# A change to a kernel

A Trainium2 kernel in raw Bass. Each change is traced through the code before it is run; then its result is given, and at the end why.

## The inputs

From the reference program:

~~~python
kernel_name = 'mk_perceiver_d1_seqx_r4_75c85e'
~~~

The reference program's inputs, by name, type and shape:

~~~text
x: float32 [2, 64, 256]
ctx_1024: float32 [2, 1024, 256]
L0_xattn_Wq: float32 [256, 256]
L0_xattn_Wk: float32 [256, 256]
L0_xattn_Wv: float32 [256, 256]
L0_xattn_gru_wih: float32 [768, 256]
L0_xattn_gru_whh: float32 [768, 256]
L0_xattn_gru_bih: float32 [768]
L0_xattn_gru_bhh: float32 [768]
L0_xattn_slot_norm_w: float32 [256]
L0_xattn_input_norm_w: float32 [256]
L0_ffn_Wg: float32 [256, 8]
L0_ffn_bg: float32 [8]
L0_ffn_W1: float32 [8, 256, 1024]
L0_ffn_b1: float32 [8, 1024]
L0_ffn_W2: float32 [8, 1024, 256]
L0_ffn_b2: float32 [8, 256]
L0_ffn_gamma: float32 [256]
L0_ffn_beta: float32 [256]
~~~

## The kernel

This version passes the check below.

~~~python
from contextlib import ExitStack
import concourse.bass as bass
from concourse import mybir
F32 = mybir.dt.float32
U32 = mybir.dt.uint32
ALU = mybir.AluOpType
ACT = mybir.ActivationFunctionType
AX_X = mybir.AxisListType.X
P = 128
PI = 3.1415927410125732
class Steps:
    def __init__(self, sem):
        self.sem, self.base, self.local, self.turn, self.per_turn = sem, 0, 0, None, 0
    def after(self, instruction):
        instruction.then_inc(self.sem, 1)
        self.local += 1
        return self.local
    def count(self, local):
        if self.turn is None:
            return self.base + local
        return self.turn * self.per_turn + (self.base + local)
    def enter(self, turn, per_turn):
        self.base, self.local, self.turn, self.per_turn = self.base + self.local, 0, turn, per_turn
    def leave(self, turns):
        assert self.local == self.per_turn, (self.local, self.per_turn)
        self.base, self.local, self.turn = self.base + turns * self.per_turn, 0, None
def perceiver_layer(nc, x, ctx, attn_w, gru_w, expert_w, cols, rows, b2, out):
    B, M, D = ctx.shape
    T = x.shape[0]
    K = T // B
    C = D // P
    E = expert_w.shape[0]
    MT = M // P
    FC = (expert_w.shape[2] // (2 * C)) // P
    FF = FC * P
    G = 3 * C
    TURNS = 3
    HEADS = 16
    DK = D // HEADS
    RMS_EPS, SUM_EPS, LN_EPS, GATE_EPS = 1e-6, 1e-6, 1e-5, 1e-8
    SCALE = float(D) ** -0.5
    assert T == P and B == 2 and C == 2
    W_SLOT, W_IN = 0, C
    B_IH = 2 * C
    B_HH = B_IH + G
    B1 = B_HH + G
    WG = B1 + E * FC
    NCOLS = WG + C * E
    R_IN, R_BG, R_GAMMA, R_BETA = 0, D, D + E, 2 * D + E
    NROWS = 3 * D + E
    assert cols.shape[1] == NCOLS and rows.shape[1] == NROWS
    with ExitStack() as stack:
        def sb(name, shape, dt=F32):
            return stack.enter_context(nc.sbuf_tensor(name, shape, dt))
        def sem(name):
            return stack.enter_context(nc.semaphore(name))
        bank = [None] * 8
        scores_ps = stack.enter_context(nc.psum_tensor("scores_ps", [P, MT, B, T], F32))
        gates_ps = stack.enter_context(nc.psum_tensor("gates_ps", [P, 4 * C, T], F32))
        for i in range(4):
            bank[i] = scores_ps[:, i * MT // 4:(i + 1) * MT // 4, :, :].rearrange("p t b k -> p (t b k)")
        for i in range(2):
            bank[4 + i] = gates_ps[:, i * 2 * C:(i + 1) * 2 * C, :].rearrange("p g k -> p (g k)")
        for i in (6, 7):
            bank[i] = stack.enter_context(nc.psum_tensor(f"bank{i}", [P, 512], F32))[:, :]
        def inside(area):
            at = [0]
            def place(shape):
                n = 1
                for k in shape[1:]:
                    n *= k
                assert at[0] + n <= area.shape[1]
                view = area[:, at[0]:at[0] + n]
                at[0] += n
                if len(shape) == 3:
                    view = view.rearrange("p (a b) -> p a b", a=shape[1])
                return view
            return place
        w1w2 = sb("w1w2", [P, E, 2 * C * FF])
        ctx_n = sb("ctx_n", [P, B, MT, D + 1])
        ctx_t = sb("ctx_t", [P, C, B * M])
        aw = sb("aw", [P, 3, C, D])
        gw = sb("gw", [P, 2, C, G * P])
        w_qk = sb("w_qk", [P, C, D])
        w_vi = sb("w_vi", [P, C, G * P])
        colv = sb("colv", [P, NCOLS])
        rowv = sb("rowv", [P, NROWS])
        b2s = sb("b2s", [E, D])
        xs = sb("xs", [P, D])
        xn = sb("xn", [P, D])
        ident = sb("ident", [P, P])
        ones = sb("ones", [P, P])
        same_batch = sb("same_batch", [P, P])
        same_slot = sb("same_slot", [P, P])
        slots = sb("slots", [P, C, T])
        attn = sb("attn", [P, MT, B, K])
        neg_max = sb("neg_max", [P, MT, B])
        den = sb("den", [P, MT, B])
        loop_tile = inside(aw[:, :, :, :].rearrange("p w c d -> p (w c d)"))
        sq = loop_tile([P, C, T])
        q_t = loop_tile([P, C, T])
        rz = loop_tile([P, 2 * C, T])
        hh = loop_tile([P, C, T])
        half_slots = loop_tile([P, C, T])
        rh = sb("rh", [P, C, T])
        nn = sb("nn", [P, C, T])
        u_n = sb("u_n", [P, D])
        u_t = sb("u_t", [P, C, T])
        rms = sb("rms", [P, T])
        rrms = sb("rrms", [P, T])
        c_inv = sb("c_inv", [P, 1])
        b_rz = sb("b_rz", [P, 2 * C])
        b_hn = sb("b_hn", [P, C])
        ms = sb("ms", [P, B, MT])
        rms_ctx = sb("rms_ctx", [P, B, MT])
        r_ctx = sb("r_ctx", [P, B, MT])
        st6 = sb("st6", [P, 6])
        mv = sb("mv", [P, 2])
        dev = sb("dev", [P, 1])
        eps = sb("eps", [P, 3])
        rstd = sb("rstd", [P, 1])
        later = inside(ctx_t[:, :, :].rearrange("p c m -> p (c m)"))
        x1 = later([P, D])
        red = later([P, DK])
        mean_h = later([P, 1])
        m_t = sb("m_t", [DK, P])
        ang = later([P, P])
        mixw = later([P, P])
        row_sum = sb("row_sum", [P, 1])
        row_inv = sb("row_inv", [P, 1])
        x2 = later([P, D])
        xf_t = later([P, C, T])
        gl = later([P, E])
        g8 = later([P, 8])
        gneg = later([P, 1])
        gsum = later([P, 1])
        ginv = later([P, 1])
        gtop = later([P, 8])
        gix = sb("gix", [P, 8], U32)
        gixf = later([P, 8])
        iota = sb("iota", [P, E])
        pick = later([P, 2, E])
        cw = later([P, E])
        cw_t = sb("cw_t", [E, P])
        h_t = later([P, 4, T])
        acc = later([P, D])
        fin = later([P, D])
        x_in, cols_in, rows_in, b2_in = sem("x_in"), sem("cols_in"), sem("rows_in"), sem("b2_in")
        aw_in, wih_in, whh_in = sem("aw_in"), sem("wih_in"), sem("whh_in")
        ctx_in = [[sem(f"ctx_in{b}_{h}") for h in range(2)] for b in range(B)]
        expert_in = [sem(f"expert_in{e}") for e in range(E)]
        out_done = sem("out_done")
        pool_step, consts_ready = sem("pool_step"), sem("consts_ready")
        vec_step = sem("vec_step")
        ln_ready = sem("ln_ready")
        eps_ready = sem("eps_ready")
        var_ready = sem("var_ready")
        dev_ready = sem("dev_ready")
        x1n_ready = sem("x1n_ready")
        ctx_sq = sem("ctx_sq")
        ctx_sq_vec = sem("ctx_sq_vec")
        ctx_rms = sem("ctx_rms")
        r_ready = sem("r_ready")
        ctx_n_act, ctx_n_vec = sem("ctx_n_act"), sem("ctx_n_vec")
        pair_t = sem("pair_t")
        pair_act, pair_vec = sem("pair_act"), sem("pair_vec")
        x_t = sem("x_t")
        w_qk_done, w_vi_done = sem("w_qk_done"), sem("w_vi_done")
        w_qk_out = sem("w_qk_out")
        w_vi_vec, w_vi_act = sem("w_vi_vec"), sem("w_vi_act")
        slots_ready = sem("slots_ready")
        sq_ready = sem("sq_ready")
        ssq_ready = sem("ssq_ready")
        rms_ready = sem("rms_ready")
        q_raw = sem("q_raw")
        gh_ready = sem("gh_ready")
        q_ready = sem("q_ready")
        scores_ready = sem("scores_ready")
        max_ready = sem("max_ready")
        exp_ready = sem("exp_ready")
        attn_ready = sem("attn_ready")
        u_raw = sem("u_raw")
        u_n_ready = sem("u_n_ready")
        u_turned = sem("u_turned")
        u_ready = sem("u_ready")
        r_done, z_done = sem("r_done"), sem("z_done")
        xn_done = sem("xn_done")
        r_gate = sem("r_gate")
        z_gate = sem("z_gate")
        n_pre = sem("n_pre")
        n_ready = sem("n_ready")
        slots_back = sem("slots_back")
        red_ready, m_raw, m_ready, ang_raw = sem("red_ready"), sem("m_raw"), sem("m_ready"), sem("ang_raw")
        ang_ready, sin_ready, sin2_ready, mix_exp, mix_ready = (
            sem("ang_ready"), sem("sin_ready"), sem("sin2_ready"), sem("mix_exp"), sem("mix_ready"))
        mixed = sem("mixed")
        xf_ready = sem("xf_ready")
        gate_raw, gate_ready, gate_exp, cw_ready, cw_turned, cw_t_ready, bias2 = (
            sem("gate_raw"), sem("gate_ready"), sem("gate_exp"), sem("cw_ready"), sem("cw_turned"),
            sem("cw_t_ready"), sem("bias2"))
        hidden, gelu_done, down_done, y_ready, y_folded = (
            sem("hidden"), sem("gelu_done"), sem("down_done"), sem("y_ready"), sem("y_folded"))
        fin_ready = sem("fin_ready")
        r_ps = bank[6][:, 0:C * T].rearrange("p (c k) -> p c k", c=C)
        q_ps = bank[6][:, C * T:2 * C * T].rearrange("p (c k) -> p c k", c=C)
        z_ps = gates_ps[:, 0:C, :]
        hn_ps = gates_ps[:, 2 * C:3 * C, :]
        xn_ps = [gates_ps[:, 3 * C, :], q_ps[:, 0, :]]
        u_ps = bank[7][:, 0:D + 1]
        ut_ps = [bank[3 - c][:, 0:T] for c in range(C)]
        ssq_ps = bank[7][:, 512 - T:512]
        GROUPS = 4
        GT = MT // GROUPS
        def group(tile, g):
            return tile[:, g * GT:(g + 1) * GT]
        def own_scores(g):
            v = group(scores_ps, g).rearrange("p t b (h k) -> p t (b h) k", h=B)
            return v[:, :, 0:B * B:B + 1, :]
        pair_banks = [4, 5, 7]
        PAIRS = B * MT // 2
        def context_tile(b, t):
            return ctx_n[:, b, t, 0:D].rearrange("p (c m) -> p c m", c=C)
        def squares_at(b, t):
            o = (b * MT + t) * P
            return ctx_t[:, :, o:o + P]
        def pair_act_count(j):
            return j // 2 + 1
        def pair_vec_count(j):
            return (j + 1) // 2
        block = stack.enter_context(nc.Block())
        @block.sync
        def _(sp):
            sp.dma_start(xs[:, :], x[:, :]).then_inc(x_in, 16)
            sp.dma_start(colv[:, :], cols[:, :]).then_inc(cols_in, 16)
            sp.dma_start(aw[:, :, :, :], attn_w[:, :, :, :]).then_inc(aw_in, 16)
            def load_context(b):
                src = ctx[b].rearrange("(p t) d -> p t d", t=MT)
                for h in range(2):
                    part = slice(h * MT // 2, (h + 1) * MT // 2)
                    sp.dma_start(ctx_n[:, b, part, 0:D], src[:, part, :]).then_inc(ctx_in[b][h], 16)
            load_context(0)
            sp.dma_start(gw[:, 0, :, :], gru_w[:, 0, :, :]).then_inc(wih_in, 16)
            load_context(1)
            sp.dma_start(gw[:, 1, :, :], gru_w[:, 1, :, :]).then_inc(whh_in, 16)
            sp.dma_start(rowv[:, :], rows.to_broadcast([P, NROWS])).then_inc(rows_in, 16)
            sp.dma_start(b2s[:, :], b2[:, :]).then_inc(b2_in, 16)
            for e in range(E):
                sp.dma_start(w1w2[:, e, :], expert_w[e]).then_inc(expert_in[e], 16)
            sp.wait_ge(fin_ready, 1)
            sp.dma_start(out[:, :], fin[:, :]).then_inc(out_done, 16)
            sp.wait_ge(out_done, 16)
        @block.gpsimd
        def _(pool):
            def diagonal(m, base):
                return pool.affine_select(out=m[:, :], in_=m[:, :], compare_op=ALU.not_equal, fill=1.0,
                                          base=base, pattern=[[-1, P]], channel_multiplier=1)
            pool.memset(eps[:, 0:1], RMS_EPS).then_inc(eps_ready, 1)
            pool.memset(eps[:, 1:2], LN_EPS).then_inc(eps_ready, 1)
            pool.memset(eps[:, 2:3], SUM_EPS / P).then_inc(eps_ready, 1)
            pool.memset(ident[:, :], 0.0).then_inc(pool_step, 1)
            pool.wait_ge(pool_step, 1)
            diagonal(ident, 0).then_inc(consts_ready, 1)
            pool.memset(ones[:, :], 1.0).then_inc(consts_ready, 1)
            pool.memset(ctx_n[:, :, :, D:D + 1], 1.0).then_inc(consts_ready, 1)
            pool.memset(same_batch[:, :], 0.0).then_inc(pool_step, 1)
            pool.memset(same_slot[:, :], 0.0).then_inc(pool_step, 1)
            pool.wait_ge(pool_step, 3)
            for b in range(B):
                pool.memset(same_batch[b * K:(b + 1) * K, b * K:(b + 1) * K], 1.0).then_inc(consts_ready, 1)
            pool.wait_ge(consts_ready, 3 + B)
            for i, base in enumerate((0, K, -K)):
                diagonal(same_slot, base).then_inc(pool_step, 1)
                pool.wait_ge(pool_step, 4 + i)
            pool.iota(iota[:, :], pattern=[[1, E]], base=0, channel_multiplier=0,
                      allow_small_or_imprecise_dtypes=True).then_inc(consts_ready, 1)
        CONSTS = 3 + B + 1
        @block.scalar
        def _(act):
            def context_squares(b):
                for t in range(1, MT, 2):
                    act.wait_ge(ctx_in[b][t * 2 // MT], 16)
                    last = act.activation(squares_at(b, t), context_tile(b, t), ACT.Square,
                                          accum_out=ms[:, b, t:t + 1])
                last.then_inc(ctx_sq, 1)
            def context_scale(b):
                act.wait_ge(ctx_sq, b + 1)
                act.wait_ge(ctx_sq_vec, b + 1)
                act.activation(rms_ctx[:, b, :], ms[:, b, :], ACT.Sqrt, scale=1.0 / D, bias=eps[:, 0:1])\
                   .then_inc(ctx_rms, 1)
                act.wait_ge(r_ready, b + 1)
                for t in range(1, MT, 2):
                    act.activation(ctx_n[:, b, t, 0:D], ctx_n[:, b, t, 0:D], ACT.Copy,
                                   scale=r_ctx[:, b, t:t + 1]).then_inc(ctx_n_act, 1)
            def copy_pairs(b):
                for j in range(b * MT // 2, (b + 1) * MT // 2, 2):
                    act.wait_ge(pair_t, j + 1)
                    src = bank[pair_banks[j % 3]].rearrange("p (c m) -> p c m", c=C)
                    act.activation(ctx_t[:, :, j * 2 * P:(j + 1) * 2 * P], src, ACT.Copy).then_inc(pair_act, 1)
            def deviation(n):
                act.wait_ge(var_ready, n)
                act.activation(dev[:, :], mv[:, 1:2], ACT.Sqrt, bias=eps[:, 1:2]).then_inc(dev_ready, 1)
            act.wait_ge(eps_ready, 3)
            deviation(1)
            context_squares(0)
            context_scale(0)
            context_squares(1)
            copy_pairs(0)
            context_scale(1)
            copy_pairs(1)
            act.wait_ge(w_vi_done, 1)
            act.wait_ge(cols_in, 16)
            act.activation(w_vi[:, 0, :], scores_ps[:, 0:3, :, :].rearrange("p t b k -> p (t b k)"),
                           ACT.Copy, scale=colv[:, W_IN:W_IN + 1]).then_inc(w_vi_act, 1)
            with act.Fori(0, TURNS) as turn:
                act.wait_ge(ssq_ready, turn + 1)
                act.activation(rms[:, :], ssq_ps, ACT.Sqrt, scale=1.0 / D, bias=eps[:, 0:1]).then_inc(rms_ready, 1)
                for g in range(GROUPS):
                    act.wait_ge(max_ready, turn * GROUPS + (g + 1))
                    for t in range(g * GT, (g + 1) * GT):
                        for b in range(B):
                            last = act.activation(attn[:, t, b, :], scores_ps[:, t, b, b * K:(b + 1) * K], ACT.Exp,
                                                  bias=neg_max[:, t, b:b + 1], accum_out=den[:, t, b:b + 1])
                        last.then_inc(exp_ready, 1)
                act.wait_ge(r_done, turn + 1)
                for c in range(C):
                    last = act.activation(rz[:, c, :], r_ps[:, c, :], ACT.Tanh, scale=0.5, bias=b_rz[:, c:c + 1])
                last.then_inc(r_gate, 1)
                act.wait_ge(z_done, turn + 1)
                for c in range(C):
                    act.activation(rz[:, C + c, :], z_ps[:, c, :], ACT.Tanh, scale=0.5,
                                   bias=b_rz[:, C + c:C + c + 1]).then_inc(z_gate, 1)
                for c in range(C):
                    act.wait_ge(n_pre, turn * C + (c + 1))
                    act.activation(nn[:, c, :], nn[:, c, :], ACT.Tanh,
                                   bias=colv[:, B_IH + 2 * C + c:B_IH + 2 * C + c + 1]).then_inc(n_ready, 1)
            deviation(2)
            act.wait_ge(ang_ready, 1)
            act.activation(ang[:, :], ang[:, :], ACT.Sin, scale=0.5).then_inc(sin_ready, 1)
            act.wait_ge(sin2_ready, 1)
            act.activation(mixw[:, :], mixw[:, :], ACT.Exp).then_inc(mix_exp, 1)
            deviation(3)
            act.wait_ge(gate_ready, 1)
            act.activation(gl[:, :], gl[:, :], ACT.Exp, bias=gneg[:, 0:1], accum_out=gsum[:, 0:1])\
               .then_inc(gate_exp, 1)
            for n in range(E * FC):
                act.wait_ge(hidden, n + 1)
                if n >= 4:
                    act.wait_ge(down_done, n - 3)
                act.activation(h_t[:, n % 4, :], bank[n % 4][:, 0:T], ACT.Gelu,
                               bias=colv[:, B1 + n:B1 + n + 1]).then_inc(gelu_done, 1)
            deviation(4)
        @block.tensor
        def _(pe):
            pe.wait_ge(eps_ready, 3)
            pe.wait_ge(consts_ready, 3)
            pe.wait_ge(ln_ready, 1)
            for c in range(C):
                last = pe.transpose(q_ps[:, c, :], xn[:, c * P:(c + 1) * P], ident[:, :])
            last.then_inc(x_t, 1)
            pe.wait_ge(aw_in, 16)
            for i in range(C):
                for c in range(C):
                    last = pe.matmul(bank[3][:, i * D:(i + 1) * D], aw[:, 0, c, i * P:(i + 1) * P],
                                     aw[:, 1, c, :], start=(c == 0), stop=(c == C - 1))
            last.then_inc(w_qk_done, 1)
            def turn_pair(j):
                b, t = divmod(2 * j, MT)
                pe.wait_ge(ctx_n_vec, b * MT // 2 + t // 2 + 1)
                pe.wait_ge(ctx_n_act, b * MT // 2 + t // 2 + 1)
                if j >= 3:
                    if (j - 3) % 2:
                        pe.wait_ge(pair_vec, pair_vec_count(j - 3))
                    else:
                        pe.wait_ge(pair_act, pair_act_count(j - 3))
                for c in range(C):
                    for k in range(2):
                        o = (2 * c + k) * P
                        last = pe.transpose(bank[pair_banks[j % 3]][:, o:o + P],
                                            ctx_n[:, b, t + k, c * P:(c + 1) * P], ident[:, :])
                last.then_inc(pair_t, 1)
            def combine(i):
                for g0, g1 in ((0, 2 * C), (2 * C, G)) if i == 0 else ((0, C), (C, G)):
                    at = (i * G + g0) * P
                    dst = bank[at // 512][:, at % 512:at % 512 + (g1 - g0) * P]
                    for c in range(C):
                        last = pe.matmul(dst, aw[:, 2, c, i * P:(i + 1) * P], gw[:, 0, c, g0 * P:g1 * P],
                                         start=(c == 0), stop=(c == C - 1))
                last.then_inc(w_vi_done, 1)
            pe.wait_ge(wih_in, 16)
            combine(0)
            for j in range(PAIRS // 2):
                turn_pair(j)
            combine(1)
            for j in range(PAIRS // 2, PAIRS):
                turn_pair(j)
            pe.wait_ge(whh_in, 16)
            with pe.Fori(0, TURNS) as turn:
                def hidden_gate(gate, dst, c):
                    for i in range(C):
                        g = gate * C + i
                        last = pe.matmul(dst[:, i, :], gw[:, 1, c, g * P:(g + 1) * P], slots[:, c, :],
                                         start=(i == 0 and c == 0), stop=False, skip_group_check=True)
                    return last
                for c in range(C):
                    pe.wait_ge(slots_ready, turn * C + (c + 1))
                    hidden_gate(0, r_ps, c)
                pe.wait_ge(w_qk_out, 1)
                for i in range(C):
                    for c in range(C):
                        last = pe.matmul(q_ps[:, i, :], w_qk[:, c, i * P:(i + 1) * P], slots[:, c, :],
                                         start=False, stop=(c == C - 1), skip_group_check=True)
                last.then_inc(q_raw, 1)
                pe.wait_ge(pair_act, PAIRS // 2)
                pe.wait_ge(pair_vec, PAIRS // 2)
                pe.wait_ge(sq_ready, turn + 1)
                for c in range(C):
                    last = pe.matmul(ssq_ps, ones[:, :], sq[:, c, :], start=(c == 0), stop=(c == C - 1))
                last.then_inc(ssq_ready, 1)
                for c in range(C):
                    last = hidden_gate(2, hn_ps, c)
                last.then_inc(gh_ready, 1)
                for c in range(C):
                    hidden_gate(1, z_ps, c)
                pe.wait_ge(w_vi_act, 1)
                pe.wait_ge(w_vi_vec, 1)
                pe.wait_ge(q_ready, turn + 1)
                for g in range(GROUPS):
                    for t in range(g * GT, (g + 1) * GT):
                        for b in range(B):
                            for c in range(C):
                                o = (b * MT + t) * P
                                last = pe.matmul(scores_ps[:, t, b, :], ctx_t[:, c, o:o + P], q_t[:, c, :],
                                                 start=(c == 0), stop=(c == C - 1))
                    last.then_inc(scores_ready, 1)
                for t in range(MT):
                    pe.wait_ge(attn_ready, turn * MT + (t + 1))
                    for b in range(B):
                        last = pe.matmul(u_ps[b * K:(b + 1) * K, :], attn[:, t, b, :], ctx_n[:, b, t, :],
                                         start=(t == 0), stop=(t == MT - 1), skip_group_check=True)
                    if t == 0:
                        pe.matmul(u_ps[:, D:D + 1], ones[:, :], eps[:, 2:3], start=False, stop=False,
                                  skip_group_check=True)
                last.then_inc(u_raw, 1)
                for c in range(C):
                    pe.wait_ge(u_n_ready, turn * C + (c + 1))
                    pe.transpose(ut_ps[c], u_n[:, c * P:(c + 1) * P], ident[:, :]).then_inc(u_turned, 1)
                def input_gate(i, dst, c, **flags):
                    return pe.matmul(dst, w_vi[:, c, i * P:(i + 1) * P], u_t[:, c, :],
                                     stop=(c == C - 1), skip_group_check=True, **flags)
                for c in range(C):
                    pe.wait_ge(u_ready, turn * C + (c + 1))
                    for i in range(C):
                        last = input_gate(i, r_ps[:, i, :], c, start=False)
                last.then_inc(r_done, 1)
                for i in range(C):
                    for c in range(C):
                        last = input_gate(C + i, z_ps[:, i, :], c, start=False)
                last.then_inc(z_done, 1)
                for i in range(C):
                    if i == 1:
                        pe.wait_ge(r_gate, turn + 1)
                    for c in range(C):
                        last = input_gate(2 * C + i, xn_ps[i], c, start=(i == 1 and c == 0))
                    last.then_inc(xn_done, 1)
            pe.wait_ge(slots_ready, (TURNS + 1) * C)
            for c in range(C):
                last = pe.transpose(bank[6][:, c * P:(c + 1) * P], slots[:, c, :], ident[:, :])
            last.then_inc(slots_back, 1)
            pe.wait_ge(consts_ready, CONSTS)
            pe.wait_ge(red_ready, 1)
            pe.matmul(bank[7][0:DK, 0:P], red[:, :], same_slot[:, :], start=True, stop=True).then_inc(m_raw, 1)
            pe.wait_ge(m_ready, 1)
            pe.matmul(bank[7][:, P:2 * P], m_t[:, :], m_t[:, :], start=True, stop=True).then_inc(ang_raw, 1)
            pe.wait_ge(x1n_ready, 1)
            pe.wait_ge(mix_ready, 1)
            pe.matmul(bank[6][:, 0:D], mixw[:, :], xn[:, :], start=True, stop=True).then_inc(mixed, 1)
            pe.wait_ge(ln_ready, 2)
            for c in range(C):
                last = pe.transpose(bank[7][:, c * T:(c + 1) * T], xn[:, c * P:(c + 1) * P], ident[:, :])
            last.then_inc(x_t, 1)
            pe.wait_ge(xf_ready, 1)
            for c in range(C):
                last = pe.matmul(bank[6][:, 0:E], xf_t[:, c, :], colv[:, WG + c * E:WG + (c + 1) * E],
                                 start=(c == 0), stop=(c == C - 1))
            last.then_inc(gate_raw, 1)
            def up(n):
                e, f = divmod(n, FC)
                if f == 0:
                    pe.wait_ge(expert_in[e], 16)
                if n >= 4:
                    pe.wait_ge(gelu_done, n - 3)
                for c in range(C):
                    last = pe.matmul(bank[n % 4][:, 0:T], w1w2[:, e, c * FF + f * P:c * FF + (f + 1) * P],
                                     xf_t[:, c, :], start=(c == 0), stop=(c == C - 1))
                last.then_inc(hidden, 1)
            def down(n):
                e, f = divmod(n, FC)
                pe.wait_ge(gelu_done, n + 1)
                if f == 0 and e >= 2:
                    pe.wait_ge(y_folded, e - 1)
                o = C * FF + f * D
                last = pe.matmul(bank[4 + e % 2][:, 0:D], h_t[:, n % 4, :], w1w2[:, e, o:o + D],
                                 start=(f == 0), stop=(f == FC - 1))
                last.then_inc(down_done, 1)
            LAG = 2
            for n in range(E * FC + LAG):
                if n < E * FC:
                    up(n)
                if n >= LAG:
                    down(n - LAG)
                if n == 6:
                    pe.wait_ge(cw_ready, 1)
                    pe.transpose(bank[7][0:E, 256:256 + P], cw[:, :], ident[:, :]).then_inc(cw_turned, 1)
                if n == 8:
                    pe.wait_ge(cw_t_ready, 1)
                    pe.wait_ge(b2_in, 16)
                    pe.matmul(bank[6][:, 256:256 + D], cw_t[:, :], b2s[:, :], start=True, stop=True)\
                      .then_inc(bias2, 1)
        @block.vector
        def _(dve):
            steps = Steps(vec_step)
            def step(instruction):
                dve.wait_ge(vec_step, steps.count(steps.after(instruction)))
            def layernorm_stats(src):
                step(dve.bn_stats(st6[:, :], src))
                dve.bn_aggr(mv[:, :], st6[:, :]).then_inc(var_ready, 1)
            def layernorm_scale(n):
                dve.wait_ge(dev_ready, n)
                step(dve.reciprocal(rstd[:, :], dev[:, :]))
            def layernorm(dst, src):
                return dve.tensor_scalar(dst, src, mv[:, 0:1], rstd[:, 0:1], ALU.subtract, ALU.mult)
            dve.wait_ge(x_in, 16)
            layernorm_stats(xs[:, :])
            layernorm_scale(1)
            layernorm(xn[:, :], xs[:, :]).then_inc(ln_ready, 1)
            dve.wait_ge(cols_in, 16)
            step(dve.tensor_tensor(b_rz[:, :], colv[:, B_IH:B_IH + 2 * C], colv[:, B_HH:B_HH + 2 * C], ALU.add))
            dve.tensor_scalar(b_rz[:, :], b_rz[:, :], 0.5, None, ALU.mult)
            dve.tensor_scalar(b_hn[:, :], colv[:, B_HH + 2 * C:B_HH + G], 0.5, None, ALU.mult)
            dve.wait_ge(x_t, 1)
            dve.tensor_copy(slots[:, :, :], q_ps).then_inc(slots_ready, C)
            def context_squares(b):
                for t in range(0, MT, 2):
                    dve.wait_ge(ctx_in[b][t * 2 // MT], 16)
                    last = dve.tensor_tensor_reduce(squares_at(b, t), context_tile(b, t), context_tile(b, t), 1.0, 0.0,
                                                    ALU.mult, ALU.add, ms[:, b, t:t + 1])
                last.then_inc(ctx_sq_vec, 1)
            def context_scale(b):
                dve.wait_ge(ctx_rms, b + 1)
                dve.reciprocal(r_ctx[:, b, :], rms_ctx[:, b, :]).then_inc(r_ready, 1)
                dve.wait_ge(r_ready, b + 1)
                for t in range(0, MT, 2):
                    dve.tensor_scalar(ctx_n[:, b, t, 0:D], ctx_n[:, b, t, 0:D], r_ctx[:, b, t:t + 1], None,
                                      ALU.mult).then_inc(ctx_n_vec, 1)
            def copy_pairs(b):
                for j in range(b * MT // 2 + 1, (b + 1) * MT // 2, 2):
                    dve.wait_ge(pair_t, j + 1)
                    src = bank[pair_banks[j % 3]].rearrange("p (c m) -> p c m", c=C)
                    dve.tensor_copy(ctx_t[:, :, j * 2 * P:(j + 1) * 2 * P], src).then_inc(pair_vec, 1)
            context_squares(0)
            context_scale(0)
            context_squares(1)
            copy_pairs(0)
            context_scale(1)
            copy_pairs(1)
            dve.wait_ge(w_qk_done, 1)
            dve.wait_ge(rows_in, 16)
            for i in range(C):
                last = dve.scalar_tensor_tensor(
                    out=w_qk[:, i, :], in0=bank[3][:, i * D:(i + 1) * D],
                    scalar=colv[:, W_SLOT + i:W_SLOT + i + 1], in1=rowv[:, R_IN:R_IN + D],
                    op0=ALU.mult, op1=ALU.mult)
            last.then_inc(w_qk_out, 1)
            dve.wait_ge(w_vi_done, C)
            dve.wait_ge(w_vi_act, 1)
            dve.tensor_scalar(w_vi[:, 1, :], scores_ps[:, 3:6, :, :].rearrange("p t b k -> p (t b k)"),
                              colv[:, W_IN + 1:W_IN + 2], None, ALU.mult).then_inc(w_vi_vec, 1)
            def per_chunk(col):
                return col.unsqueeze(2).to_broadcast([P, C, T])
            with dve.Fori(0, TURNS) as turn:
                steps.enter(turn, STEPS_PER_TURN)
                dve.wait_ge(slots_ready, (turn + 1) * C)
                dve.tensor_tensor(sq[:, :, :], slots[:, :, :], slots[:, :, :], ALU.mult).then_inc(sq_ready, 1)
                half = steps.after(dve.tensor_scalar(half_slots[:, :, :], slots[:, :, :], 0.5, None, ALU.mult))
                dve.wait_ge(rms_ready, turn + 1)
                step(dve.reciprocal(rrms[:, :], rms[:, :]))
                dve.wait_ge(q_raw, turn + 1)
                dve.scalar_tensor_tensor(out=q_t[:, :, :], in0=q_ps, scalar=SCALE,
                                         in1=rrms[:, :].unsqueeze(1).to_broadcast([P, C, T]),
                                         op0=ALU.mult, op1=ALU.mult).then_inc(q_ready, 1)
                dve.wait_ge(gh_ready, turn + 1)
                step(dve.scalar_tensor_tensor(out=hh[:, :, :], in0=hn_ps, scalar=0.5,
                                              in1=per_chunk(b_hn[:, :]), op0=ALU.mult, op1=ALU.add))
                def maximum(g):
                    dve.wait_ge(scores_ready, turn * GROUPS + (g + 1))
                    dve.tensor_reduce(group(neg_max, g), own_scores(g), AX_X, ALU.max, negate=True)\
                       .then_inc(max_ready, 1)
                def normalise(g):
                    for t in range(g * GT, (g + 1) * GT):
                        dve.wait_ge(exp_ready, turn * MT + (t + 1))
                        step(dve.reciprocal(den[:, t, :], den[:, t, :]))
                        dve.tensor_tensor(attn[:, t, :, :], attn[:, t, :, :],
                                          den[:, t, :].unsqueeze(2).to_broadcast([P, B, K]), ALU.mult)\
                           .then_inc(attn_ready, 1)
                for g in range(GROUPS):
                    maximum(g)
                    if g >= 1:
                        normalise(g - 1)
                normalise(GROUPS - 1)
                dve.wait_ge(u_raw, turn + 1)
                step(dve.reciprocal(c_inv[:, :], u_ps[:, D:D + 1]))
                for c in range(C):
                    dve.tensor_scalar(u_n[:, c * P:(c + 1) * P], u_ps[:, c * P:(c + 1) * P], c_inv[:, 0:1], None,
                                      ALU.mult).then_inc(u_n_ready, 1)
                for c in range(C):
                    dve.wait_ge(u_turned, turn * C + (c + 1))
                    dve.tensor_copy(u_t[:, c, :], ut_ps[c]).then_inc(u_ready, 1)
                dve.wait_ge(r_gate, turn + 1)
                step(dve.scalar_tensor_tensor(out=rh[:, :, :], in0=rz[:, 0:C, :], scalar=1.0, in1=hh[:, :, :],
                                              op0=ALU.add, op1=ALU.mult))
                dve.wait_ge(vec_step, steps.count(half))
                kept = []
                for c in range(C):
                    dve.wait_ge(xn_done, turn * C + (c + 1))
                    dve.tensor_tensor(nn[:, c, :], xn_ps[c], rh[:, c, :], ALU.add).then_inc(n_pre, 1)
                    dve.wait_ge(z_gate, turn * C + (c + 1))
                    kept.append(steps.after(dve.scalar_tensor_tensor(
                        out=half_slots[:, c, :], in0=rz[:, C + c, :], scalar=1.0, in1=half_slots[:, c, :],
                        op0=ALU.add, op1=ALU.mult)))
                for c in range(C):
                    dve.wait_ge(vec_step, steps.count(kept[c]))
                    dve.wait_ge(n_ready, turn * C + (c + 1))
                    step(dve.scalar_tensor_tensor(out=hh[:, c, :], in0=rz[:, C + c, :], scalar=1.0,
                                                  in1=nn[:, c, :], op0=ALU.subtract, op1=ALU.mult))
                    dve.scalar_tensor_tensor(out=slots[:, c, :], in0=hh[:, c, :], scalar=-0.5,
                                             in1=half_slots[:, c, :], op0=ALU.mult, op1=ALU.add)\
                       .then_inc(slots_ready, 1)
            steps.leave(TURNS)
            dve.wait_ge(slots_back, 1)
            step(dve.tensor_tensor(x1[:, :], bank[6][:, 0:D], xs[:, :], ALU.add))
            layernorm_stats(x1[:, :])
            dve.wait_ge(var_ready, 2)
            step(dve.tensor_scalar(mean_h[:, :], mv[:, 0:1], float(HEADS), None, ALU.mult))
            step(dve.tensor_reduce(red[:, :], x1[:, :].rearrange("p (h k) -> p k h", h=HEADS), AX_X, ALU.add))
            layernorm_scale(2)
            dve.tensor_scalar(red[:, :], red[:, :], mean_h[:, 0:1], rstd[:, 0:1], ALU.subtract, ALU.mult)\
               .then_inc(red_ready, 1)
            layernorm(xn[:, :], x1[:, :]).then_inc(x1n_ready, 1)
            dve.wait_ge(m_raw, 1)
            dve.tensor_scalar(m_t[:, :], bank[7][0:DK, 0:P], 1.0 / (B * HEADS), None, ALU.mult).then_inc(m_ready, 1)
            dve.wait_ge(ang_raw, 1)
            dve.tensor_scalar(ang[:, :], bank[7][:, P:2 * P], PI, -PI, ALU.min, ALU.max).then_inc(ang_ready, 1)
            dve.wait_ge(sin_ready, 1)
            dve.tensor_tensor(mixw[:, :], ang[:, :], ang[:, :], ALU.mult).then_inc(sin2_ready, 1)
            dve.wait_ge(consts_ready, CONSTS)
            dve.wait_ge(mix_exp, 1)
            dve.tensor_tensor_reduce(mixw[:, :], mixw[:, :], same_batch[:, :], 1.0, 0.0, ALU.mult, ALU.add,
                                     row_sum[:, :]).then_inc(mix_ready, 1)
            dve.wait_ge(mix_ready, 1)
            step(dve.reciprocal(row_inv[:, :], row_sum[:, :]))
            dve.wait_ge(mixed, 1)
            step(dve.scalar_tensor_tensor(out=x2[:, :], in0=bank[6][:, 0:D], scalar=row_inv[:, 0:1],
                                          in1=x1[:, :], op0=ALU.mult, op1=ALU.add))
            layernorm_stats(x2[:, :])
            layernorm_scale(3)
            layernorm(xn[:, :], x2[:, :]).then_inc(ln_ready, 1)
            dve.wait_ge(x_t, 2)
            dve.tensor_copy(xf_t[:, :, :], bank[7][:, 0:C * T].rearrange("p (c k) -> p c k", c=C))\
               .then_inc(xf_ready, 1)
            dve.wait_ge(gate_raw, 1)
            step(dve.tensor_tensor(gl[:, :], bank[6][:, 0:E], rowv[:, R_BG:R_BG + E], ALU.add))
            dve.tensor_reduce(gneg[:, :], gl[:, :], AX_X, ALU.max, negate=True).then_inc(gate_ready, 1)
            dve.wait_ge(gate_exp, 1)
            step(dve.reciprocal(ginv[:, :], gsum[:, :]))
            step(dve.tensor_scalar(gl[:, :], gl[:, :], ginv[:, 0:1], None, ALU.mult))
            step(dve.max(g8[:, :], gl[:, :]))
            step(dve.max_index(gix[:, :], g8[:, :], gl[:, :]))
            step(dve.tensor_copy(gixf[:, :], gix[:, :]))
            step(dve.tensor_scalar(gtop[:, 0:1], g8[:, 0:1], g8[:, 1:2], GATE_EPS, ALU.add, ALU.add))
            step(dve.reciprocal(gtop[:, 1:2], gtop[:, 0:1]))
            step(dve.tensor_scalar(gtop[:, 2:4], g8[:, 0:2], gtop[:, 1:2], None, ALU.mult))
            for i in range(2):
                step(dve.tensor_scalar(pick[:, i, :], iota[:, :], gixf[:, i:i + 1], gtop[:, 2 + i:3 + i],
                                       ALU.is_equal, ALU.mult))
            dve.tensor_tensor(cw[:, :], pick[:, 0, :], pick[:, 1, :], ALU.add).then_inc(cw_ready, 1)
            dve.wait_ge(cw_turned, 1)
            dve.tensor_copy(cw_t[:, :], bank[7][0:E, 256:256 + P]).then_inc(cw_t_ready, 1)
            dve.wait_ge(bias2, 1)
            dve.tensor_tensor(x2[:, :], x2[:, :], rowv[:, R_BETA:R_BETA + D], ALU.add)
            step(dve.tensor_copy(acc[:, :], bank[6][:, 256:256 + D]))
            dve.wait_ge(cw_ready, 1)
            for e in range(E):
                dve.wait_ge(down_done, FC * (e + 1))
                dve.scalar_tensor_tensor(out=acc[:, :], in0=bank[4 + e % 2][:, 0:D], scalar=cw[:, e:e + 1],
                                         in1=acc[:, :], op0=ALU.mult, op1=ALU.add).then_inc(y_folded, 1)
                dve.wait_ge(y_folded, e + 1)
            layernorm_stats(acc[:, :])
            dve.wait_ge(var_ready, 4)
            dve.scalar_tensor_tensor(out=acc[:, :], in0=acc[:, :], scalar=mv[:, 0:1], in1=rowv[:, R_GAMMA:R_GAMMA + D],
                                     op0=ALU.subtract, op1=ALU.mult)
            layernorm_scale(4)
            dve.scalar_tensor_tensor(out=fin[:, :], in0=acc[:, :], scalar=rstd[:, 0:1], in1=x2[:, :],
                                     op0=ALU.mult, op1=ALU.add).then_inc(fin_ready, 1)
STEPS_PER_TURN = 17
def kernel(**inputs):
    import numpy as np
    import concourse.bacc as bacc
    from concourse.bass_utils import run_bass_kernel_spmd
    a = {k: np.asarray(v) for k, v in inputs.items()}
    B, K, D = a["x"].shape
    C = D // P
    E = a["L0_ffn_Wg"].shape[1]
    FF = a["L0_ffn_W1"].shape[2]
    def chunked(w):
        return w.reshape(-1, P, w.shape[-1]).transpose(1, 0, 2)
    def column(v):
        return v.reshape(-1, P).T
    x = a["x"].reshape(B * K, D)
    attn_w = np.stack([chunked(a[f"L0_xattn_W{n}"]) for n in "qkv"], axis=1)
    gru_w = np.stack([chunked(a[f"L0_xattn_gru_w{n}h"].T) for n in "ih"], axis=1)
    w1 = a["L0_ffn_W1"].reshape(E, C, P, FF).transpose(0, 2, 1, 3).reshape(E, P, C * FF)
    w2 = a["L0_ffn_W2"].reshape(E, FF // P, P, D).transpose(0, 2, 1, 3).reshape(E, P, C * FF)
    expert_w = np.concatenate([w1, w2], axis=2)
    cols = np.concatenate(
        [column(a["L0_xattn_slot_norm_w"]), column(a["L0_xattn_input_norm_w"]), column(a["L0_xattn_gru_bih"]),
         column(a["L0_xattn_gru_bhh"]), column(a["L0_ffn_b1"].reshape(-1)),
         chunked(a["L0_ffn_Wg"]).reshape(P, C * E)], axis=1)
    rows = np.concatenate([a["L0_xattn_input_norm_w"], a["L0_ffn_bg"], a["L0_ffn_gamma"], a["L0_ffn_beta"]])[None]
    arrays = {"in_x": x, "in_ctx": a["ctx_1024"], "in_attn_w": attn_w, "in_gru_w": gru_w,
              "in_expert_w": expert_w, "in_cols": cols, "in_rows": rows, "in_b2": a["L0_ffn_b2"]}
    arrays = {k: np.ascontiguousarray(v) for k, v in arrays.items()}
    nc = bacc.Bacc("TRN2", target_bir_lowering=False, num_devices=1)
    args = [nc.dram_tensor(n, v.shape, mybir.dt.from_np(v.dtype), kind="ExternalInput").ap()
            for n, v in arrays.items()]
    out = nc.dram_tensor("out", x.shape, F32, kind="ExternalOutput").ap()
    perceiver_layer(nc, *args, out)
    r = run_bass_kernel_spmd(nc, [arrays], core_ids=[0])
    return r.results[0]["out"].reshape(B, K, D)
~~~

## The check

Each version is built for the chip and then run in the instruction-level simulator with its race detector on. The run must end, and the outputs must be finite and agree with the reference within bounds. A version can fail by a data race, a semaphore race, a deadlock, NaN or inf, wrong values, a read of memory that it has not written, or a refusal by the build. The simulator fills memory that was never written with NaN and refuses most reads of bytes that still belong to an earlier tile.

## Change 1, to the kernel above

~~~diff
--- before.py
+++ after.py
@@ -46,8 +46,8 @@
     B1 = B_HH + G
     WG = B1 + E * FC
     NCOLS = WG + C * E
-    R_IN, R_BG, R_GAMMA, R_BETA = 0, D, D + E, 2 * D + E
-    NROWS = 3 * D + E
+    R_BG, R_GAMMA, R_BETA = 0, E, D + E
+    NROWS = 2 * D + E
     assert cols.shape[1] == NCOLS and rows.shape[1] == NROWS
     with ExitStack() as stack:
         def sb(name, shape, dt=F32):
@@ -146,7 +146,7 @@
         acc = later([P, D])
         fin = later([P, D])
         x_in, cols_in, rows_in, b2_in = sem("x_in"), sem("cols_in"), sem("rows_in"), sem("b2_in")
-        aw_in, wih_in, whh_in = sem("aw_in"), sem("wih_in"), sem("whh_in")
+        wqk_in, wv_in, wih_in, whh_in = sem("wqk_in"), sem("wv_in"), sem("wih_in"), sem("whh_in")
         ctx_in = [[sem(f"ctx_in{b}_{h}") for h in range(2)] for b in range(B)]
         expert_in = [sem(f"expert_in{e}") for e in range(E)]
         out_done = sem("out_done")
@@ -227,18 +227,21 @@
             return j // 2 + 1
         def pair_vec_count(j):
             return (j + 1) // 2
+        def combined(i):
+            return ((bank[2 * i], slice(0, 512)), (bank[2 * i + 1][:, 0:G * P - 512], slice(512, G * P)))
         block = stack.enter_context(nc.Block())
         @block.sync
         def _(sp):
             sp.dma_start(xs[:, :], x[:, :]).then_inc(x_in, 16)
             sp.dma_start(colv[:, :], cols[:, :]).then_inc(cols_in, 16)
-            sp.dma_start(aw[:, :, :, :], attn_w[:, :, :, :]).then_inc(aw_in, 16)
+            sp.dma_start(aw[:, 0:2, :, :], attn_w[:, 0:2, :, :]).then_inc(wqk_in, 16)
             def load_context(b):
                 src = ctx[b].rearrange("(p t) d -> p t d", t=MT)
                 for h in range(2):
                     part = slice(h * MT // 2, (h + 1) * MT // 2)
                     sp.dma_start(ctx_n[:, b, part, 0:D], src[:, part, :]).then_inc(ctx_in[b][h], 16)
             load_context(0)
+            sp.dma_start(aw[:, 2, :, :], attn_w[:, 2, :, :]).then_inc(wv_in, 16)
             sp.dma_start(gw[:, 0, :, :], gru_w[:, 0, :, :]).then_inc(wih_in, 16)
             load_context(1)
             sp.dma_start(gw[:, 1, :, :], gru_w[:, 1, :, :]).then_inc(whh_in, 16)
@@ -303,14 +306,15 @@
             deviation(1)
             context_squares(0)
             context_scale(0)
+            copy_pairs(0)
             context_squares(1)
-            copy_pairs(0)
             context_scale(1)
-            copy_pairs(1)
             act.wait_ge(w_vi_done, 1)
             act.wait_ge(cols_in, 16)
-            act.activation(w_vi[:, 0, :], scores_ps[:, 0:3, :, :].rearrange("p t b k -> p (t b k)"),
-                           ACT.Copy, scale=colv[:, W_IN:W_IN + 1]).then_inc(w_vi_act, 1)
+            for src, cols_of in combined(0):
+                last = act.activation(w_vi[:, 0, cols_of], src, ACT.Copy, scale=colv[:, W_IN:W_IN + 1])
+            last.then_inc(w_vi_act, 1)
+            copy_pairs(1)
             with act.Fori(0, TURNS) as turn:
                 act.wait_ge(ssq_ready, turn + 1)
                 act.activation(rms[:, :], ssq_ps, ACT.Sqrt, scale=1.0 / D, bias=eps[:, 0:1]).then_inc(rms_ready, 1)
@@ -357,7 +361,7 @@
             for c in range(C):
                 last = pe.transpose(q_ps[:, c, :], xn[:, c * P:(c + 1) * P], ident[:, :])
             last.then_inc(x_t, 1)
-            pe.wait_ge(aw_in, 16)
+            pe.wait_ge(wqk_in, 16)
             for i in range(C):
                 for c in range(C):
                     last = pe.matmul(bank[3][:, i * D:(i + 1) * D], aw[:, 0, c, i * P:(i + 1) * P],
@@ -379,17 +383,17 @@
                                             ctx_n[:, b, t + k, c * P:(c + 1) * P], ident[:, :])
                 last.then_inc(pair_t, 1)
             def combine(i):
-                for g0, g1 in ((0, 2 * C), (2 * C, G)) if i == 0 else ((0, C), (C, G)):
-                    at = (i * G + g0) * P
-                    dst = bank[at // 512][:, at % 512:at % 512 + (g1 - g0) * P]
+                for dst, cols_of in combined(i):
                     for c in range(C):
-                        last = pe.matmul(dst, aw[:, 2, c, i * P:(i + 1) * P], gw[:, 0, c, g0 * P:g1 * P],
+                        last = pe.matmul(dst, aw[:, 2, c, i * P:(i + 1) * P], gw[:, 0, c, cols_of],
                                          start=(c == 0), stop=(c == C - 1))
                 last.then_inc(w_vi_done, 1)
+            for j in range(PAIRS // 2):
+                turn_pair(j)
+            pe.wait_ge(wv_in, 16)
             pe.wait_ge(wih_in, 16)
             combine(0)
-            for j in range(PAIRS // 2):
-                turn_pair(j)
+            pe.wait_ge(w_qk_out, 1)
             combine(1)
             for j in range(PAIRS // 2, PAIRS):
                 turn_pair(j)
@@ -404,9 +408,7 @@
                 for c in range(C):
                     pe.wait_ge(slots_ready, turn * C + (c + 1))
                     hidden_gate(0, r_ps, c)
-                pe.wait_ge(w_qk_out, 1)
-                for i in range(C):
-                    for c in range(C):
+                    for i in range(C):
                         last = pe.matmul(q_ps[:, i, :], w_qk[:, c, i * P:(i + 1) * P], slots[:, c, :],
                                          start=False, stop=(c == C - 1), skip_group_check=True)
                 last.then_inc(q_raw, 1)
@@ -423,7 +425,7 @@
                     hidden_gate(1, z_ps, c)
                 pe.wait_ge(w_vi_act, 1)
                 pe.wait_ge(w_vi_vec, 1)
-                pe.wait_ge(q_ready, turn + 1)
+                pe.wait_ge(q_ready, turn * C + C)
                 for g in range(GROUPS):
                     for t in range(g * GT, (g + 1) * GT):
                         for b in range(B):
@@ -559,35 +561,35 @@
                     dve.tensor_copy(ctx_t[:, :, j * 2 * P:(j + 1) * 2 * P], src).then_inc(pair_vec, 1)
             context_squares(0)
             context_scale(0)
+            copy_pairs(0)
+            dve.wait_ge(w_qk_done, 1)
+            for i in range(C):
+                last = dve.tensor_scalar(w_qk[:, i, :], bank[3][:, i * D:(i + 1) * D],
+                                         colv[:, W_SLOT + i:W_SLOT + i + 1], SCALE, ALU.mult, ALU.mult)
+            last.then_inc(w_qk_out, 1)
             context_squares(1)
-            copy_pairs(0)
             context_scale(1)
+            def square_slots():
+                dve.tensor_tensor(sq[:, :, :], slots[:, :, :], slots[:, :, :], ALU.mult).then_inc(sq_ready, 1)
+            dve.wait_ge(w_vi_done, C)
+            dve.wait_ge(slots_ready, C)
+            square_slots()
             copy_pairs(1)
-            dve.wait_ge(w_qk_done, 1)
-            dve.wait_ge(rows_in, 16)
-            for i in range(C):
-                last = dve.scalar_tensor_tensor(
-                    out=w_qk[:, i, :], in0=bank[3][:, i * D:(i + 1) * D],
-                    scalar=colv[:, W_SLOT + i:W_SLOT + i + 1], in1=rowv[:, R_IN:R_IN + D],
-                    op0=ALU.mult, op1=ALU.mult)
-            last.then_inc(w_qk_out, 1)
-            dve.wait_ge(w_vi_done, C)
-            dve.wait_ge(w_vi_act, 1)
-            dve.tensor_scalar(w_vi[:, 1, :], scores_ps[:, 3:6, :, :].rearrange("p t b k -> p (t b k)"),
-                              colv[:, W_IN + 1:W_IN + 2], None, ALU.mult).then_inc(w_vi_vec, 1)
+            for src, cols_of in combined(1):
+                last = dve.tensor_scalar(w_vi[:, 1, cols_of], src, colv[:, W_IN + 1:W_IN + 2], None, ALU.mult)
+            last.then_inc(w_vi_vec, 1)
             def per_chunk(col):
                 return col.unsqueeze(2).to_broadcast([P, C, T])
             with dve.Fori(0, TURNS) as turn:
                 steps.enter(turn, STEPS_PER_TURN)
                 dve.wait_ge(slots_ready, (turn + 1) * C)
-                dve.tensor_tensor(sq[:, :, :], slots[:, :, :], slots[:, :, :], ALU.mult).then_inc(sq_ready, 1)
                 half = steps.after(dve.tensor_scalar(half_slots[:, :, :], slots[:, :, :], 0.5, None, ALU.mult))
                 dve.wait_ge(rms_ready, turn + 1)
                 step(dve.reciprocal(rrms[:, :], rms[:, :]))
                 dve.wait_ge(q_raw, turn + 1)
-                dve.scalar_tensor_tensor(out=q_t[:, :, :], in0=q_ps, scalar=SCALE,
-                                         in1=rrms[:, :].unsqueeze(1).to_broadcast([P, C, T]),
-                                         op0=ALU.mult, op1=ALU.mult).then_inc(q_ready, 1)
+                for c in range(C):
+                    dve.scalar_tensor_tensor(out=q_t[:, c, :], in0=q_ps[:, c, :], scalar=colv[:, W_IN + c:W_IN + c + 1],
+                                             in1=rrms[:, :], op0=ALU.mult, op1=ALU.mult).then_inc(q_ready, 1)
                 dve.wait_ge(gh_ready, turn + 1)
                 step(dve.scalar_tensor_tensor(out=hh[:, :, :], in0=hn_ps, scalar=0.5,
                                               in1=per_chunk(b_hn[:, :]), op0=ALU.mult, op1=ALU.add))
@@ -627,14 +629,19 @@
                     kept.append(steps.after(dve.scalar_tensor_tensor(
                         out=half_slots[:, c, :], in0=rz[:, C + c, :], scalar=1.0, in1=half_slots[:, c, :],
                         op0=ALU.add, op1=ALU.mult)))
-                for c in range(C):
-                    dve.wait_ge(vec_step, steps.count(kept[c]))
+                parts = []
+                for c in range(C):
                     dve.wait_ge(n_ready, turn * C + (c + 1))
-                    step(dve.scalar_tensor_tensor(out=hh[:, c, :], in0=rz[:, C + c, :], scalar=1.0,
-                                                  in1=nn[:, c, :], op0=ALU.subtract, op1=ALU.mult))
+                    parts.append(steps.after(dve.scalar_tensor_tensor(
+                        out=hh[:, c, :], in0=rz[:, C + c, :], scalar=1.0, in1=nn[:, c, :],
+                        op0=ALU.subtract, op1=ALU.mult)))
+                for c in range(C):
+                    dve.wait_ge(vec_step, steps.count(max(kept[c], parts[c])))
                     dve.scalar_tensor_tensor(out=slots[:, c, :], in0=hh[:, c, :], scalar=-0.5,
                                              in1=half_slots[:, c, :], op0=ALU.mult, op1=ALU.add)\
                        .then_inc(slots_ready, 1)
+                dve.wait_ge(slots_ready, (turn + 2) * C)
+                square_slots()
             steps.leave(TURNS)
             dve.wait_ge(slots_back, 1)
             step(dve.tensor_tensor(x1[:, :], bank[6][:, 0:D], xs[:, :], ALU.add))
@@ -725,7 +732,7 @@
         [column(a["L0_xattn_slot_norm_w"]), column(a["L0_xattn_input_norm_w"]), column(a["L0_xattn_gru_bih"]),
          column(a["L0_xattn_gru_bhh"]), column(a["L0_ffn_b1"].reshape(-1)),
          chunked(a["L0_ffn_Wg"]).reshape(P, C * E)], axis=1)
-    rows = np.concatenate([a["L0_xattn_input_norm_w"], a["L0_ffn_bg"], a["L0_ffn_gamma"], a["L0_ffn_beta"]])[None]
+    rows = np.concatenate([a["L0_ffn_bg"], a["L0_ffn_gamma"], a["L0_ffn_beta"]])[None]
     arrays = {"in_x": x, "in_ctx": a["ctx_1024"], "in_attn_w": attn_w, "in_gru_w": gru_w,
               "in_expert_w": expert_w, "in_cols": cols, "in_rows": rows, "in_b2": a["L0_ffn_b2"]}
     arrays = {k: np.ascontiguousarray(v) for k, v in arrays.items()}
~~~

### Trace

1. The hunks in order.
- Row layout: `R_IN` goes; `R_BG, R_GAMMA, R_BETA = 0, E, D + E`, `NROWS = 2 * D + E`.
- `aw_in` splits into `wqk_in` and `wv_in`.
- `combined(i)` names banks 2i and 2i+1.
- SP: `aw` loads in two DMAs, the value part after context 0.
- ACT: `copy_pairs(0)` precedes `context_squares(1)`; `w_vi[:, 0]` is made from `combined(0)` before `copy_pairs(1)`.
- PE: `wqk_in` wait; pairs 0 to 3 before `combine(0)`; `w_qk_out` waited before `combine(1)`; q matmuls join the slot chunk loop; `q_ready` count becomes `turn * C + C`.
- DVE before the loop: new order, `w_qk` by `tensor_scalar`, the `rows_in` and `w_vi_act` waits gone, `square_slots()` added.
- DVE in the loop: q_t per chunk, `parts`, squares at the end.
- Host: `rows` drops the input norm weight.

2. Sizes: D=256, C=2, B=2, K=64, M=1024, MT=8, G=6, PAIRS=8. `combined(0)` is bank 0 (512 columns) and bank 1 columns 0 to 255, giving 768 columns. `combined(1)` is bank 2 and bank 3 columns 0 to 255. Each matmul stays within one bank.

3. Does `combine(1)` overwrite the q/k product in bank 3 too soon? DVE reads bank 3 and signals `w_qk_out`, and PE has `pe.wait_ge(w_qk_out, 1)` before `combine(1)`. `combine(0)` touches only banks 0 and 1. This closes there.

4. Can ACT and DVE now meet in a bank, with `w_vi_act` no longer waited by DVE? ACT reads banks 0 and 1, DVE reads 2 and 3. The Trainium skill's PSUM page makes a collision a matter of the same bank and quadrant. PE returns to banks 0 to 3 for scores only after both `w_vi_act` and `w_vi_vec`. No meeting.

5. Does the new order close a wait cycle? PE pairs 0, 1, 2 need batch 0 scaled, which ACT and DVE do first. Pair 3 needs `pair_act >= 1`, ACT's j=0 copy, now directly after scale(0). DVE copies j=1 and j=3, then `w_qk_done` has long been signalled, then gives `w_qk_out`. PE runs combine(0) and combine(1). Pair 4 needs `pair_vec >= 1`, pair 5 `pair_act >= 2`, both met by batch 0. ACT's `w_vi_done >= 1` and DVE's `w_vi_done >= 2` precede pair 4 on PE. Pair 6 needs `pair_vec >= 2`; pair 7 needs `pair_act >= 3`, ACT's j=4 copy. No cycle.

6. Does copying batch 0 into `ctx_t` disturb batch 1's square scratch? Copies j=0..3 cover columns 0 to 1023; `squares_at(1, t)` begins at (8+t)*128 = 1024. Disjoint.

7. `sq` lies over `aw` elements 0 to 255. DVE writes it first after `w_vi_done >= 2`, which follows PE's reads of q and k weights and PE's waits for `wqk_in` and `wv_in`. The loop tiles over the value part, from element 1024, are also written after it. Ordered.

8. Later writes of `sq`: at the end of turn 0, DVE waits `slots_ready >= 4` (2 initial plus 2), then writes. PE's read of turn 0 is before `ssq_ready`, then ACT's `rms_ready`, which DVE waited. `sq_ready` reaches 1, 2, 3, and 4 after the last turn; PE asks for 1, 2, 3. No semaphore mismatch.

9. q matmuls in bank 6: the first r matmul of each turn has start with c=0, i=0 and clears the bank's bits. q chunk writes with c=0 then overwrite, c=1 adds. In turn 1 PE may write `q_ps[:, 0]`, which is also `xn_ps[1]`, after `slots_ready >= 3`. DVE's read of `xn_ps[1]` for `nn[:, 1]` precedes the slots write in its strict FIFO queue, and that read's `n_pre` signal leads to ACT's `n_ready` for c=1, waited before the slots write. Safe.

10. Values: input norm formerly multiplied output column d of `w_qk`; now `colv[:, W_IN + c]` multiplies partition p of q chunk c, d = cP + p. SCALE moved to `w_qk`. The product is the same. `q_ready` reaches 2, 4, 6; PE asks 2, 4, 6.

11. Steps per turn: half 1, rrms 2, hh 3, eight reciprocals 11, c_inv 12, rh 13, kept 15, parts 17. This agrees with 17. `max(kept[c], parts[c])` is 16 and 17, covering both operands of the slots write.

12. Row offsets: host order bg, gamma, beta with lengths E, D, D fits 0, E, D+E. Who still reads `rowv`? DVE does: `rowv[:, R_BG:R_BG + E]` in the gate add, then beta and gamma near the end. The bytes come from `sp.dma_start(rowv[:, :], ...).then_inc(rows_in, 16)`.

13. Which wait orders that DMA before the gate add? The only wait in the earlier code was `dve.wait_ge(rows_in, 16)` ahead of the `w_qk` product. It was deleted with that block and no hunk adds another. PE, ACT and SP never wait on `rows_in`.

14. Might another semaphore carry the order? PE waits `whh_in`, issued before the rows DMA, and up to the gate add has `wqk_in`, `wv_in`, `wih_in`, the context through others, all earlier DMAs. `b2_in` and `expert_in` are waited after the gate matmul, for other DMAs. The Trainium skill's DMA page says completion is not FIFO per issuing engine and that only the full increment means that all of a DMA's data has landed. So `whh_in` says nothing of it, and the later DMAs' counts are waited only after the gate matmul. DVE's read of `rowv` in the gate add has no order with the DMA's write.

15. Weighing: in time the rows DMA most likely lands long before three turns end, so values would look right, but the detector judges order and the missing wait is there on every schedule. No deadlock, count or space fault was found elsewhere. The forecast is a data race on `rowv` between the row DMA and the DVE gate add.

Verdict before the run: it fails with a data race (chance of passing: 4 in 100).

### Result

The version failed with a data race.

~~~text
RaceCondition: Single-core race (core 0)
READ(rowv) without proper synchronization with prior op WRITE(rowv) that updates rows_in to 16, but this READ only waited on rows_in >= 0. The prior op is SDMA packets on HWDGE queue of SP (qSPDynamicHW) engines 0,1,2,3,4,5,6,7,8,9,10,11,12,13,14,15 (#10 on engine 0).
Prior Instruction I-62 :  SP DMACopy out=[dt.float32@rowv_set:[[520, 128], [1, 520]]] in=[dt.float32@in_rows_set:[[0, 128], [1, 520]]] queue=qSPDynamicHW mode=Copy oob_is_err=True cce_op=AluOpType.bypass single_packet=False ant_dge_precooked=True  update:S[rows_in]+=16
Current Instruction I-1243 : DVE TensorTensor wait:S[gate_raw]>=1 out=[dt.float32@ctx_t_set+1041:[[4096, 128], [1, 8]]] in=[dt.float32@bank6_set:[[512, 128], [1, 8]], dt.float32@rowv_set:[[520, 128], [1, 8]]] op=AluOpType.add  update:S[vec_step]++1
~~~

## Trying a fix

Steps 13 and 14 found this fault: I-1243, the DVE gate add, reads `rowv` after waiting on `rows_in` >= 0 only, while I-62 brings it to 16. The repair supplies a DVE wait for 16 before that first read; placed there, it also covers the later beta and gamma reads.

~~~diff
--- before.py
+++ after.py
@@ -675,4 +675,5 @@
             dve.tensor_copy(xf_t[:, :, :], bank[7][:, 0:C * T].rearrange("p (c k) -> p c k", c=C))\
                .then_inc(xf_ready, 1)
+            dve.wait_ge(rows_in, 16)
             dve.wait_ge(gate_raw, 1)
             step(dve.tensor_tensor(gl[:, :], bank[6][:, 0:E], rowv[:, R_BG:R_BG + E], ALU.add))
~~~

The new wait asks for the full increment of the row DMA, and all three DVE reads of `rowv` follow it in the same queue. SP issues that DMA without waiting on any engine, so no cycle arises, and no count or space total changes. The remaining risk is a second fault later in the kernel that the first stop hid, such as a race in the reordered slot loop or the expert tail. Chance of passing: 88 in 100.

The patched version passed the check.

The pass confirms that the wait orders the row load before the DVE reads of `rowv`, and that no second fault hid behind the first within the check; the patched version was not run on a chip. The patch cures the fault and gives up no part of the change. The same wait anywhere earlier on DVE, such as before its turn loop, would also serve.

## Why change 1 failed

The deciding rule is on the Trainium skill's DMA page: only the full increment means that a DMA's data has landed, and before the gate add DVE had waited for nothing that shows this of the row DMA. Before the change, the one wait ahead of the `w_qk` product covered the later gate, beta and gamma reads as well. On a chip the gate could read stale bytes. The load is issued long before, so a late arrival is unlikely in time, but nothing excludes it (not run).

The trace in hindsight. The forecast of the race was right. Step 13 decided it by listing the deleted `rows_in` wait and finding no other, and step 14 ruled out the other loads' semaphores. The counts hold on a recount: 17 steps per turn, `q_ready` at 2, 4, 6, and `sq_ready` at 1 to 4. The patched version differs from the failing one only by the added wait, so it keeps the reordering examined in steps 3 to 11. Its pass agrees with their closing of the doubts on bank 3, the pair waits, `sq` over `aw`, and bank 6, as far as the simulator checks them. The remark in step 15 that values would look right was not tested by a run.

To carry over. When a change removes or moves a wait on a DMA's semaphore, for example together with the first consumer of the loaded buffer, list every remaining reader and writer of that buffer and find which wait, on its own engine or carried to it by another, now covers each.
